# A change to a kernel

A Trainium2 kernel in Tile for eight cores. Each change is traced through the code before it is run; then its result is given, and at the end why.

## The inputs

From the reference program:

~~~python
kernel_name = 'mk_conv_attn_hybrid_d2_conv_nhwc384_r4_77bb5d'
~~~

The reference program's inputs, by name, type and shape, before any split over the cores:

~~~text
x: bfloat16 [8, 32, 32, 96]
L0_conv_Wg: bfloat16 [96, 8]
L0_conv_bg: bfloat16 [8]
L0_conv_W1: bfloat16 [8, 96, 384]
L0_conv_b1: bfloat16 [8, 384]
L0_conv_W2: bfloat16 [8, 384, 96]
L0_conv_b2: bfloat16 [8, 96]
L1_attn_w_attn: bfloat16 [288, 96]
L1_attn_b_attn: bfloat16 [288]
L1_attn_w_proj: bfloat16 [96, 96]
L1_attn_b_proj: bfloat16 [96]
L1_ffn_gate_w: bfloat16 [96, 4]
L1_ffn_gate_b: bfloat16 [4]
L1_ffn_w1: bfloat16 [4, 96, 384]
L1_ffn_b1: bfloat16 [4, 384]
L1_ffn_w2: bfloat16 [4, 384, 96]
L1_ffn_b2: bfloat16 [4, 96]
~~~

## The kernel

This version passes the check below.

~~~python
from concourse import bass, mybir
from concourse.masks import make_identity
from concourse.libnrt import PhysicalAddress, get_dma_mask_from_physical, logical_to_physical_core_id
BF = mybir.dt.bfloat16
F32 = mybir.dt.float32
ACTF = mybir.ActivationFunctionType
ALU = mybir.AluOpType
AX = mybir.AxisListType.X
ENG = mybir.EngineType
def input_shard_spec():
    return {"x": (("core_a", "core_b", "hbm"), None, None, None)}
def kernel(tc, ins, outs):
    nc = tc.nc
    out = outs[0]
    P = 128
    D = 96
    HID = 384
    C = 8
    NE0 = 8
    NE1 = 4
    H = 6
    ins = {k: v[tuple(slice(None) for _ in v.shape)] for k, v in ins.items()}
    out = out[tuple(slice(None) for _ in out.shape)]
    with (
        tc.tile_pool(name="w", bufs=1) as wp,
        tc.tile_pool(name="work", bufs=2) as work,
        tc.tile_pool(name="hbuf", bufs=6) as hp,
        tc.tile_pool(name="pbig", bufs=2, space=bass.MemoryType.PSUM) as pbig,
        tc.tile_pool(name="py", bufs=3, space=bass.MemoryType.PSUM) as py,
        tc.tile_pool(name="psm", bufs=1, space=bass.MemoryType.PSUM) as psm,
        tc.manual_schedule(engines={ENG.Activation, ENG.DVE}),
    ):
        def sm(shape, dt=F32, name="sm"):
            return psm.tile(shape, dt, tag="sm", name=name)
        def yb(shape, dt=F32, name="yb"):
            return py.tile(shape, dt, tag="yb", name=name)
        def mm(o, lhsT, rhs, start=True, stop=True, **kw):
            return nc.tensor.matmul(o, lhsT, rhs, start=start, stop=stop, **kw)
        def blockmask(nblk, per, name):
            t = wp.tile([nblk * per, nblk, D], BF, name=name)
            nc.gpsimd.memset(t[:].rearrange("p a b -> p (a b)").bitcast(F32), 1.0019378662109375)
            nc.gpsimd.affine_select(
                out=t[:], in_=t[:], compare_op=ALU.is_ge, fill=0.0, base=0,
                pattern=[[-per, nblk], [0, D]], channel_multiplier=1,
            )
            nc.gpsimd.affine_select(
                out=t[:], in_=t[:], compare_op=ALU.is_ge, fill=0.0, base=per - 1,
                pattern=[[per, nblk], [0, D]], channel_multiplier=-1,
            )
            return t
        def ones_rows(t, eng):
            eng.memset(t[D : t.shape[0], :].bitcast(F32), 1.0019378662109375)
        x_tok = wp.tile([P, C, D], BF, name="x_tok")
        xf = ins["x"].rearrange("b h w d -> (b h w) d")
        nc.sync.dma_start(out=x_tok[:, 0:4, :], in_=xf[0:512].rearrange("(p c) d -> p c d", c=4))
        nc.scalar.dma_start(
            out=x_tok[:, 4:8, :].rearrange("p (a c) d -> p a c d", a=2),
            in_=xf[512:1024].rearrange("(a p c) d -> p a c d", a=2, c=2),
        )
        w1 = wp.tile([P, NE0, HID], BF, name="w1")
        w1v = ins["L0_conv_W1"].rearrange("e d f -> d e f")
        ones = wp.tile([P, 1], BF, name="ones")
        nc.vector.memset(ones[:], 1.0)
        tbl = wp.tile([P, 1], BF, name="tbl")
        mhalf = wp.tile([P, 8], F32, name="mhalf")
        nc.vector.memset(mhalf[:], -0.5)
        g3 = wp.tile([D, 32, 3], F32, name="g3")
        nc.vector.memset(g3[:], 1.0 / 3072.0)
        nc.vector.memset(w1[D:P].rearrange("p e f -> p (e f)").bitcast(F32), 0.0)
        nc.scalar.dma_start(out=w1[D : D + 1, :, :], in_=ins["L0_conv_b1"].unsqueeze(0))
        wg0 = wp.tile([D + 1, NE0], BF, name="wg0")
        nc.scalar.dma_start(out=wg0[0:D, :], in_=ins["L0_conv_Wg"][:, :])
        nc.sync.dma_start(out=w1[0:D, 0:2, :], in_=w1v[:, 0:2, :])
        nc.scalar.dma_start(out=wg0[D : D + 1, :], in_=ins["L0_conv_bg"].unsqueeze(0))
        nc.scalar.activation(tbl[:], ones[:], ACTF.Gelu)
        w2 = wp.tile([P, NE0, 3, D], BF, name="w2")
        w2v = ins["L0_conv_W2"].rearrange("e (p g) o -> p e g o", g=3)
        nc.scalar.dma_start(out=w2[:, 0:4], in_=w2v[:, 0:4])
        nc.sync.dma_start(out=w1[0:D, 2:8, :], in_=w1v[:, 2:8, :])
        nc.sync.dma_start(out=w2[:, 4:8], in_=w2v[:, 4:8])
        wat = wp.tile([D, 4, D], BF, name="wat")
        nc.sync.dma_start(out=wat[:, 0:3, :], in_=ins["L1_attn_w_attn"].rearrange("(s r) d -> r s d", s=3))
        nc.sync.dma_start(out=wat[:, 3, :], in_=ins["L1_attn_w_proj"][:, :])
        b2r = wp.tile([C * NE0, D], BF, name="b2r")
        nc.sync.dma_start(
            out=b2r[:], in_=ins["L0_conv_b2"].unsqueeze(0).to_broadcast([C, NE0, D])
        )
        waT = wp.tile([D + 1, 4, D], BF, name="waT")
        nc.sync.dma_start(out=waT[D : D + 1, 0:3, :], in_=ins["L1_attn_b_attn"].rearrange("(o s r) -> o s r", o=1, s=3))
        nc.sync.dma_start(out=waT[D : D + 1, 3, :], in_=ins["L1_attn_b_proj"].unsqueeze(0))
        wg1 = wp.tile([D + 1, NE1], BF, name="wg1")
        nc.sync.dma_start(out=wg1[0:D, :], in_=ins["L1_ffn_gate_w"][:, :])
        nc.sync.dma_start(out=wg1[D : D + 1, :], in_=ins["L1_ffn_gate_b"].unsqueeze(0))
        xnT = wp.tile([P, C * P], BF, name="xnT")
        ones_rows(xnT, nc.vector)
        x2T = wp.tile([P, C * P], BF, name="x2T")
        f1 = wp.tile([P, NE1, HID], BF, name="f1")
        nc.vector.memset(f1[D:P].rearrange("p e f -> p (e f)").bitcast(F32), 0.0)
        nc.sync.dma_start(out=f1[0:D, :, :], in_=ins["L1_ffn_w1"].rearrange("e d f -> d e f"))
        nc.sync.dma_start(out=f1[D : D + 1, :, :], in_=ins["L1_ffn_b1"].unsqueeze(0))
        f2 = wp.tile([P, NE1, 3, D], BF, name="f2")
        nc.sync.dma_start(out=f2[:], in_=ins["L1_ffn_w2"].rearrange("e (p g) o -> p e g o", g=3))
        fb2r = wp.tile([4 * NE1, D], BF, name="fb2r")
        nc.sync.dma_start(
            out=fb2r[:], in_=ins["L1_ffn_b2"].unsqueeze(0).to_broadcast([4, NE1, D])
        )
        ones_rows(x2T, nc.vector)
        ident = wp.tile([P, P], BF, name="ident")
        make_identity(nc, ident[:])
        nc.gpsimd.affine_select(
            out=g3[:], in_=g3[:], compare_op=ALU.is_ge, fill=0.0, base=0,
            pattern=[[-3, 32], [0, 3]], channel_multiplier=1,
        )
        nc.gpsimd.affine_select(
            out=g3[:], in_=g3[:], compare_op=ALU.is_ge, fill=0.0, base=2,
            pattern=[[3, 32], [0, 3]], channel_multiplier=-1,
        )
        b2blk = blockmask(C, NE0, "b2blk")
        fb2blk = blockmask(4, NE1, "fb2blk")
        warm = yb([P, 512], F32, "warm")
        for _ in range(5):
            mm(warm[:], ones[:].to_broadcast([P, P]), ones[:].to_broadcast([P, 512]))
        gram = sm([D, D + 1], F32, "gram")
        for i in range(8):
            xc = x_tok[:, i, :]
            mm(gram[:, 0:D], xc, xc, start=(i == 0), stop=(i == 7), skip_group_check=True)
            mm(gram[:, D : D + 1], xc, ones[:], start=False, stop=(i == 7), skip_group_check=True)
        xT_ps = yb([D, C * P], BF, "xT_ps")
        for i in range(8):
            nc.tensor.transpose(xT_ps[:, i * P : (i + 1) * P], x_tok[:, i, :], ident[:])
        junk = work.tile([D, D], F32, name="junk")
        st = work.tile([D, 3], F32, name="st")
        nc.vector.scalar_tensor_tensor(
            out=junk[:], in0=gram[:, 0:D], scalar=1.0, in1=ident[0:D, 0:D],
            op0=ALU.mult, op1=ALU.mult, accum_out=st[:, 1:2],
        )
        nc.vector.tensor_copy(out=st[:, 0:1], in_=gram[:, D : D + 1])
        nc.vector.tensor_scalar(out=st[:, 2:3], in0=gram[:, D : D + 1], scalar1=-1.0, scalar2=None, op0=ALU.mult)
        gst_ps = sm([D, 3], F32, "gst_ps")
        mm(gst_ps[:], g3[:].rearrange("p a b -> p (a b)"), st[:])
        for _ in range(4):
            mm(warm[:], ones[:].to_broadcast([P, P]), ones[:].to_broadcast([P, 512]))
        gst = work.tile([D, 3], F32, name="gst")
        nc.vector.tensor_copy(out=gst[:], in_=gst_ps[:])
        gvar = work.tile([D, 2], F32, name="gvar")
        nc.vector.scalar_tensor_tensor(
            out=gvar[:, 0:1], in0=gst[:, 0:1], scalar=gst[:, 2:3], in1=gst[:, 1:2],
            op0=ALU.mult, op1=ALU.add,
        )
        nc.vector.tensor_scalar(
            out=gvar[:, 0:1], in0=gvar[:, 0:1], scalar1=0.0, scalar2=1e-5, op0=ALU.max, op1=ALU.add
        )
        nc.gpsimd.tensor_tensor(out=gvar[:, 1:2], in0=gvar[:, 0:1], in1=mhalf[:D, 0:1], op=ALU.pow)
        for hf in range(2):
            hs = slice(hf * 512, hf * 512 + 512)
            nc.vector.tensor_scalar(
                out=xnT[0:D, hs], in0=xT_ps[:, hs], scalar1=gst[:, 2:3], scalar2=gvar[:, 1:2],
                op0=ALU.add, op1=ALU.mult,
            )
        xlT = wp.tile([D + 1, C * P], BF, name="xlT")
        yT = wp.tile([D + 1, C * P], BF, name="yT")
        va = wp.tile([P, C, H, 17], BF, name="va")
        wqk = wp.tile([D + 1, 2, P], BF, name="wqk")
        cmask = wp.tile([P, P], BF, name="cmask")
        kz = wp.tile([P, H, C * P], BF, name="kz")
        ones_rows(xlT, nc.gpsimd)
        nc.gpsimd.memset(va[:, :, :, 16:17], 1.0)
        nc.gpsimd.memset(wqk[:], 0.0)
        nc.gpsimd.memset(wqk[D : D + 1, 1, 0 : 17 * H].rearrange("p (h d) -> p h d", d=17)[:, :, 0:1], 1.0)
        nc.gpsimd.memset(cmask[:], 1.0)
        nc.gpsimd.affine_select(
            out=cmask[:], in_=cmask[:], compare_op=ALU.is_ge, fill=0.0, base=0,
            pattern=[[1, P]], channel_multiplier=-1,
        )
        nc.gpsimd.memset(kz[:, 0:3].rearrange("p h t -> p (h t)").bitcast(F32), 0.0)
        nc.gpsimd.memset(kz[:, 3:6].rearrange("p h t -> p (h t)").bitcast(F32), 0.0)
        ones_rows(yT, nc.gpsimd)
        acc = wp.tile([P, C, D], F32, name="acc")
        o_sb = wp.tile([P, C, D], BF, name="o_sb")
        gates = {"f": wp.tile([P, C, NE1], F32, name="gf")}
        def top2(lg, nch, E, name):
            m1 = work.tile([P, nch], F32, name=name + "m1")
            nc.vector.tensor_reduce(out=m1[:], in_=lg[:], axis=AX, op=ALU.max)
            l2 = work.tile([P, nch, E], F32, name=name + "l2")
            nc.vector.tensor_tensor(
                out=l2[:], in0=lg[:], in1=m1[:].unsqueeze(2).to_broadcast([P, nch, E]), op=ALU.is_ge
            )
            nc.vector.scalar_tensor_tensor(
                out=l2[:], in0=l2[:], scalar=-3.0e38, in1=lg[:], op0=ALU.mult, op1=ALU.add
            )
            m2 = work.tile([P, nch], F32, name=name + "m2")
            nc.vector.tensor_reduce(out=m2[:], in_=l2[:], axis=AX, op=ALU.max)
            mask = work.tile([P, nch, E], F32, name=name + "mask")
            nc.vector.tensor_tensor(
                out=mask[:], in0=lg[:], in1=m2[:].unsqueeze(2).to_broadcast([P, nch, E]), op=ALU.is_ge
            )
            return m1, m2, mask
        def top2_steps(lg, nch, E, name):
            m1 = work.tile([P, nch], F32, name=name + "m1")
            nc.vector.tensor_reduce(out=m1[:], in_=lg[:], axis=AX, op=ALU.max)
            yield 1
            l2 = work.tile([P, nch, E], F32, name=name + "l2")
            nc.vector.tensor_tensor(
                out=l2[:], in0=lg[:], in1=m1[:].unsqueeze(2).to_broadcast([P, nch, E]), op=ALU.is_ge
            )
            nc.vector.scalar_tensor_tensor(
                out=l2[:], in0=l2[:], scalar=-3.0e38, in1=lg[:], op0=ALU.mult, op1=ALU.add
            )
            m2 = work.tile([P, nch], F32, name=name + "m2")
            nc.vector.tensor_reduce(out=m2[:], in_=l2[:], axis=AX, op=ALU.max)
            yield 1
            mask = work.tile([P, nch, E], F32, name=name + "mask")
            nc.vector.tensor_tensor(
                out=mask[:], in0=lg[:], in1=m2[:].unsqueeze(2).to_broadcast([P, nch, E]), op=ALU.is_ge
            )
            return m1, m2, mask
        def conv_gates():
            lp = sm([P, C, NE0], F32, "lp")
            for c in range(C):
                mm(lp[:, c, :], xnT[0 : D + 1, c * P : (c + 1) * P], wg0[:])
            lg = work.tile([P, C, NE0], F32, name="clg")
            nc.vector.tensor_copy(out=lg[:], in_=lp[:])
            m1, m2, mask = top2(lg, C, NE0, "c")
            s = work.tile([P, C], F32, name="cs")
            nc.vector.tensor_tensor(out=s[:], in0=m1[:], in1=m2[:], op=ALU.add)
            d = work.tile([P, C, NE0], F32, name="cd")
            nc.vector.scalar_tensor_tensor(
                out=d[:], in0=s[:].unsqueeze(2).to_broadcast([P, C, NE0]), scalar=-0.5, in1=lg[:],
                op0=ALU.mult, op1=ALU.add,
            )
            t = work.tile([P, C, NE0], F32, name="ct")
            nc.scalar.activation(t[:], d[:], ACTF.Tanh)
            nc.vector.tensor_scalar(out=t[:], in0=t[:], scalar1=0.5, scalar2=0.5, op0=ALU.mult, op1=ALU.add)
            g = work.tile([P, C, NE0], F32, name="cg")
            nc.vector.tensor_tensor(out=g[:], in0=t[:], in1=mask[:], op=ALU.mult)
            gates["c"] = g
        def conv_bias():
            g = gates["c"]
            gb = work.tile([P, C * NE0], BF, name="cgb")
            nc.vector.tensor_copy(out=gb[:], in_=g[:].rearrange("p c e -> p (c e)"))
            nc.vector.tensor_tensor(
                out=b2blk[:], in0=b2blk[:], in1=b2r[:].unsqueeze(1).to_broadcast([C * NE0, C, D]), op=ALU.mult
            )
            nc.vector.tensor_tensor(
                out=fb2blk[:], in0=fb2blk[:], in1=fb2r[:].unsqueeze(1).to_broadcast([4 * NE1, 4, D]), op=ALU.mult
            )
            yield 3
            gp = sm([C * NE0, P], BF, "gp")
            nc.tensor.transpose(gp[:], gb[:], ident[:])
            gT = work.tile([C * NE0, P], BF, name="cgT")
            nc.vector.tensor_copy(out=gT[:], in_=gp[:])
            yield 2
            for hf in range(2):
                ap = sm([P, 4, D], F32, "ap")
                mm(ap[:], gT[:], b2blk[:, hf * 4 : hf * 4 + 4, :])
                bc = wp.tile([P, 4, D], F32, name="bc%d" % hf)
                if hf == 0:
                    nc.vector.tensor_copy(out=bc[:], in_=ap[:])
                    nc.gpsimd.tensor_tensor(out=acc[:, 0:4], in0=acc[:, 0:4], in1=bc[:], op=ALU.add)
                else:
                    nc.vector.tensor_tensor(out=bc[:], in0=ap[:], in1=x_tok[:, 4:8], op=ALU.add)
                    gates["bc"] = bc
                yield 1
        def wprep():
            wtp = sm([D, 4, D], BF, "wtp")
            for s in range(4):
                nc.tensor.transpose(wtp[:, s, :], wat[:, s, :], ident[:D, :D])
            nc.vector.tensor_copy(out=waT[0:D], in_=wtp[:])
            wv = waT[:, 0:2, :].rearrange("p s (h d) -> p s h d", d=16)
            wo = wqk[:, :, 0 : 17 * H].rearrange("p s (h d) -> p s h d", d=17)
            nc.vector.tensor_scalar(
                out=wo[:, 0, :, 1:17], in0=wv[:, 0], scalar1=0.25, scalar2=None, op0=ALU.mult
            )
            nc.vector.tensor_copy(out=wo[:, 1, :, 1:17], in_=wv[:, 1])
            yield 1
        def layernorm(s0, n, dst, name, gaps):
            stt = work.tile([P, n, 6], F32, name=name + "st")
            mvv = work.tile([P, n, 2], F32, name=name + "mv")
            for c in range(n):
                nc.vector.bn_stats(out=stt[:, c, :], in_=acc[:, s0 + c, :])
                if c == 1 and n > 2:
                    yield 1
            for c in range(n):
                nc.vector.bn_aggr(out=mvv[:, c, :], in_=stt[:, c, :])
            ve = work.tile([P, n], F32, name=name + "ve")
            nc.vector.tensor_scalar(out=ve[:], in0=mvv[:, :, 1], scalar1=1e-5, scalar2=None, op0=ALU.add)
            rs = work.tile([P, n], F32, name=name + "rs")
            nc.gpsimd.tensor_tensor(out=rs[:], in0=ve[:], in1=mhalf[:, 0:n], op=ALU.pow)
            yield gaps[0]
            xn = work.tile([P, n, D], BF, name=name + "xn")
            for c in range(n):
                nc.vector.tensor_scalar(
                    out=xn[:, c, :], in0=acc[:, s0 + c, :], scalar1=mvv[:, c, 0:1], scalar2=rs[:, c : c + 1],
                    op0=ALU.subtract, op1=ALU.mult,
                )
                if c == 1 and n > 2:
                    yield 1
            yield gaps[1]
            tp = sm([D, n, P], BF, name + "tp")
            for c in range(n):
                nc.tensor.transpose(tp[:, c, :], xn[:, c, :], ident[:])
            nc.vector.tensor_copy(out=dst, in_=tp[:])
            yield gaps[2]
        qf = wp.tile([P, C * P], BF, name="qf")
        kf = wp.tile([17 * H, C * P], BF, name="kf")
        def qkv(c0, n, gaps):
            hs = slice(c0 * P, (c0 + n) * P)
            yield from layernorm(c0, n, xlT[0:D, hs].rearrange("d (p c) -> d c p", c=n), "l1", gaps)
            qp = sm([P, n * P], F32, "qp")
            mm(qp[:], wqk[:, 0, :], xlT[:, hs])
            nc.vector.tensor_copy(out=qf[:, hs], in_=qp[:])
            yield 1
            kp = sm([P, n * P], F32, "kp")
            mm(kp[:], wqk[:, 1, :], xlT[:, hs])
            nc.vector.tensor_copy(out=kf[:, hs], in_=kp[0 : 17 * H, :])
            for h in range(H):
                rs = slice(17 * h, 17 * h + 17)
                nc.sync.dma_start(out=kz[rs, h, hs], in_=kf[rs, hs])
            yield 1
            vp = sm([P, n, D], F32, "vp")
            for c in range(n):
                cc = c0 + c
                mm(vp[:, c, :], xlT[:, cc * P : (cc + 1) * P], waT[:, 2, :])
            nc.vector.tensor_copy(
                out=va[:, c0 : c0 + n, :, 0:16],
                in_=vp[:].rearrange("p c (h d) -> p c h d", h=H),
            )
            yield 1
        def moe_units(s0, n, E, xT, w1t, w2t, gkey, last):
            ts = slice(s0 * P, (s0 + n) * P)
            w = n * P
            per = 1024 // w
            cur = {}
            def make(t):
                items = [divmod(per * t + i, 3) for i in range(per)]
                def produce():
                    hps = pbig.tile([P, 1024], F32, tag="big", name="hps")
                    for i, (e, f) in enumerate(items):
                        wv = w1t[:, e, :].rearrange("p (q g) -> p g q", g=3)
                        mm(hps[:, i * w : i * w + w], wv[:, f, :], xT[:, ts])
                    h = hp.tile([P, 1024], BF, tag="h", name="h")
                    nc.scalar.activation(h[:], hps[:], ACTF.Gelu)
                    cur[t] = h
                def consume():
                    h = cur.pop(t)
                    g = gates[gkey]
                    for i, (e, f) in enumerate(items):
                        if f == 0:
                            cur["y"] = yb([P, n, D], F32, "y")
                        y = cur["y"]
                        for c in range(n):
                            mm(y[:, c, :], h[:, i * w + c * P : i * w + (c + 1) * P], w2t[:, e, f, :],
                               start=(f == 0 and c == 0), stop=(f == 2), skip_group_check=True)
                        if f < 2:
                            continue
                        an = acc[:, s0 : s0 + n]
                        if e < E - 1 and not (last and s0):
                            tmp = work.tile([P, n, D], F32, tag="tmp", bufs=4, name="tmp")
                            nc.vector.tensor_tensor(
                                out=tmp[:], in0=y[:],
                                in1=g[:, s0 : s0 + n, e : e + 1].to_broadcast([P, n, D]), op=ALU.mult,
                            )
                            src = an
                            if not last and e == 0:
                                src = x_tok[:, 0:4] if s0 == 0 else gates["bc"][:, s0 - 4 : s0 - 4 + n]
                            nc.gpsimd.tensor_tensor(out=an, in0=tmp[:], in1=src, op=ALU.add)
                            continue
                        dst = o_sb if last and e == E - 1 else acc
                        for c in range(n):
                            nc.vector.scalar_tensor_tensor(
                                out=dst[:, s0 + c, :], in0=y[:, c, :], scalar=g[:, s0 + c, e : e + 1],
                                in1=acc[:, s0 + c, :], op0=ALU.mult, op1=ALU.add,
                            )
                return produce, consume
            return [make(t) for t in range(E * 3 // per)]
        o_tiles = {}
        def att_units(c0, n, order):
            cur = {"first": True}
            units = []
            banks = []
            for js in order:
                for h in range(H):
                    for j in js:
                        q0 = max(c0, j)
                        w = (c0 + n - q0) * P
                        if not banks or banks[-1][0] + w > 512:
                            banks.append([0, []])
                        banks[-1][1].append((j, h, q0, w, banks[-1][0]))
                        banks[-1][0] += w
            def make(bb):
                total = sum(b[0] for b in bb)
                items = [(j, h, q0, w, o + 512 * i) for i, b in enumerate(bb) for (j, h, q0, w, o) in b[1]]
                assert all(b[0] == 512 for b in bb[:-1])
                key = (bb[0][1][0][0], bb[0][1][0][1], c0)
                def produce():
                    s_ps = pbig.tile([P, 1024], F32, tag="big", name="s_ps")
                    for j, h, q0, w, o in items:
                        mm(s_ps[:, o : o + w], kz[:, h, j * P : (j + 1) * P], qf[:, q0 * P : q0 * P + w])
                    p = hp.tile([P, 1024], BF, tag="h", name="p")
                    nc.scalar.activation(p[:, 0:total], s_ps[:, 0:total], ACTF.Exp)
                    cur[key] = p
                def consume():
                    p = cur.pop(key)
                    diag = [o for j, h, q0, w, o in items if j >= c0]
                    while diag:
                        k = 1
                        if len(diag) > 1:
                            d = diag[1] - diag[0]
                            while k < len(diag) and diag[k] - diag[k - 1] == d:
                                k += 1
                        if k > 1:
                            if d >= P and diag[0] + d * k <= 1024:
                                pv = p[:, diag[0] : diag[0] + d * k].rearrange("p (k d) -> p k d", d=d)[:, :, 0:P]
                            else:
                                k = 1
                        if k == 1:
                            pv = p[:, diag[0] : diag[0] + P].unsqueeze(1)
                        nc.vector.tensor_tensor(
                            out=pv, in0=pv, in1=cmask[:].unsqueeze(1).to_broadcast([P, k, P]), op=ALU.mult
                        )
                        diag = diag[k:]
                    if cur["first"]:
                        o_tiles[c0] = yb([P, n, H, 17], F32, "o_ps")
                    o_ps = o_tiles[c0]
                    for j, h, q0, w, o in items:
                        for c in reversed(range(q0, c0 + n)):
                            mm(o_ps[:, c - c0, h, :], p[:, o + (c - q0) * P : o + (c - q0 + 1) * P], va[:, j, h, :],
                               start=cur["first"], stop=(j == c), skip_group_check=True)
                            cur["first"] = False
                return produce, consume
            for i in range(0, len(banks), 2):
                units.append(make(banks[i : i + 2]))
            return units
        def att_finish(c0, n, gaps):
            ts = slice(c0 * P, (c0 + n) * P)
            sl = slice(c0, c0 + n)
            o_ps = o_tiles[c0]
            rden = work.tile([P, n, H], F32, name="rden")
            nc.vector.reciprocal(out=rden[:], in_=o_ps[:, :, :, 16])
            y = work.tile([P, n, D], BF, name="yn")
            nc.vector.tensor_tensor(
                out=y[:].rearrange("p c (h d) -> p c h d", h=H), in0=o_ps[:, :, :, 0:16],
                in1=rden[:].unsqueeze(3).to_broadcast([P, n, H, 16]), op=ALU.mult,
            )
            yield gaps[0]
            tp = sm([D, n * P], BF, "ytp")
            for c in range(n):
                nc.tensor.transpose(tp[:, c * P : (c + 1) * P], y[:, c, :], ident[:])
            nc.vector.tensor_copy(out=yT[0:D, ts], in_=tp[:])
            yield gaps[1]
            pp = sm([P, n, D], F32, "pp")
            yv = yT[:, ts].rearrange("d (p c) -> d c p", c=n)
            for c in range(n):
                mm(pp[:, c, :], yv[:, c, :], waT[:, 3, :])
            nc.vector.tensor_tensor(out=acc[:, sl], in0=acc[:, sl], in1=pp[:], op=ALU.add)
            yield from layernorm(
                c0, n, x2T[0:D, ts].rearrange("d (c p) -> d c p", c=n), "l2", gaps[2]
            )
        def ffn_gates(c0, n, gaps):
            sl = slice(c0, c0 + n)
            lp = sm([P, n, NE1], F32, "flg")
            for c in range(n):
                mm(lp[:, c, :], x2T[0 : D + 1, (c0 + c) * P : (c0 + c + 1) * P], wg1[:])
            lg = work.tile([P, n, NE1], F32, name="flgs")
            nc.vector.tensor_copy(out=lg[:], in_=lp[:])
            gen = top2_steps(lg, n, NE1, "f")
            m1, m2, mask = yield from gen
            d = work.tile([P, n, NE1], F32, name="fd")
            nc.vector.tensor_tensor(
                out=d[:], in0=lg[:], in1=m1[:].unsqueeze(2).to_broadcast([P, n, NE1]), op=ALU.subtract
            )
            yield gaps[0]
            t = work.tile([P, n, NE1], F32, name="ft")
            nc.scalar.activation(t[:], d[:], ACTF.Tanh, scale=0.5)
            yield gaps[1]
            den = work.tile([P, n, NE1], F32, name="fden")
            nc.vector.tensor_scalar(out=den[:], in0=t[:], scalar1=-1.0, scalar2=1.0, op0=ALU.mult, op1=ALU.add)
            nc.vector.reciprocal(out=den[:], in_=den[:])
            ex = work.tile([P, n, NE1], F32, name="fex")
            nc.vector.scalar_tensor_tensor(
                out=ex[:], in0=t[:], scalar=1.0, in1=den[:], op0=ALU.add, op1=ALU.mult
            )
            z = work.tile([P, n], F32, name="fz")
            nc.vector.tensor_reduce(out=z[:], in_=ex[:], axis=AX, op=ALU.add)
            yield gaps[2]
            g = work.tile([P, n, NE1], F32, name="fg")
            nc.vector.tensor_tensor(out=g[:], in0=ex[:], in1=mask[:], op=ALU.mult)
            sg = work.tile([P, n], F32, name="fs")
            nc.vector.tensor_reduce(out=sg[:], in_=g[:], axis=AX, op=ALU.add)
            nc.vector.scalar_tensor_tensor(
                out=sg[:], in0=z[:], scalar=1e-9, in1=sg[:], op0=ALU.mult, op1=ALU.add
            )
            nc.vector.reciprocal(out=sg[:], in_=sg[:])
            nc.vector.tensor_tensor(
                out=gates["f"][:, sl], in0=g[:], in1=sg[:].unsqueeze(2).to_broadcast([P, n, NE1]), op=ALU.mult
            )
            gb = work.tile([P, n * NE1], BF, name="fgb")
            nc.vector.tensor_copy(out=gb[:], in_=gates["f"][:, sl].rearrange("p c e -> p (c e)"))
            yield gaps[3]
            gp = sm([n * NE1, P], BF, "fgp")
            nc.tensor.transpose(gp[:], gb[:], ident[:])
            gt = work.tile([n * NE1, P], BF, name="fgT")
            nc.vector.tensor_copy(out=gt[:], in_=gp[:])
            yield 1
            ap = sm([P, n, D], F32, "fap")
            mm(ap[:], gt[:], fb2blk[0 : n * NE1, 0:n, :])
            nc.vector.tensor_tensor(out=acc[:, sl], in0=acc[:, sl], in1=ap[:], op=ALU.add)
            yield 1
        units = []
        starts = []
        for u in (
            moe_units(0, 4, NE0, xnT, w1, w2, "c", False),
            moe_units(4, 2, NE0, xnT, w1, w2, "c", False),
            moe_units(6, 2, NE0, xnT, w1, w2, "c", False),
            att_units(0, 4, [[0], [1, 3], [2]]),
            att_units(4, 2, [[0], [1], [2], [3], [4], [5]]),
            att_units(6, 2, [[0], [1], [2], [3], [4], [5], [6], [7]]),
            moe_units(0, 4, NE1, x2T, f1, f2, "f", True),
            moe_units(4, 2, NE1, x2T, f1, f2, "f", True),
            moe_units(6, 2, NE1, x2T, f1, f2, "f", True),
        ):
            starts.append(len(units))
            units += u
        n = len(units)
        starts.append(n)
        bg = [
            (3, conv_bias(), 11, None),
            (2, wprep(), 10, None),
            (starts[1], qkv(0, 4, [2, 2, 1]), starts[3], None),
            (starts[2], qkv(4, 2, [2, 1, 1]), starts[4], None),
            (starts[3], qkv(6, 2, [2, 1, 1]), starts[5], None),
            (starts[4], att_finish(0, 4, [1, 1, [2, 2, 1]]), starts[6], None),
            (starts[4], ffn_gates(0, 4, [1, 1, 1, 1]), starts[6], 5),
            (starts[5], att_finish(4, 2, [1, 1, [2, 1, 1]]), starts[7], None),
            (starts[5], ffn_gates(4, 2, [1, 1, 1, 1]), starts[7], 7),
            (starts[6] - 1, att_finish(6, 2, [1, 1, [2, 1, 1]]), starts[8], None),
            (starts[6], ffn_gates(6, 2, [1, 1, 1, 1]), starts[8] + 3, 9),
        ]
        skips = [0] * len(bg)
        done = set()
        LOOK = 3
        for u in range(LOOK):
            units[u][0]()
        conv_gates()
        for t in range(n):
            for i, b in enumerate(bg):
                if b[2] == t + LOOK:
                    for _ in b[1]:
                        pass
                    done.add(i)
            if t + LOOK < n:
                units[t + LOOK][0]()
            units[t][1]()
            budget = 2 if starts[3] <= t < starts[6] else 1
            for i, b in enumerate(bg):
                if b[0] <= t and i not in done and (b[3] is None or b[3] in done):
                    if skips[i] > 0:
                        skips[i] -= 1
                    elif budget:
                        budget -= 1
                        r = next(b[1], None)
                        if r is None:
                            done.add(i)
                        else:
                            skips[i] = r - 1
        every = wp.tile([P, 7, C, D], BF, name="every")
        ov = out.rearrange("r h w d -> r (h w) d")
        groups = [(0, 4), (4, 2), (6, 2)]
        with tc.collective(replica_groups=[list(range(8))], shared_outs=[every[:]], sems=3) as cc:
            for arm in tc.SwitchCoreId([ENG.Pool, ENG.SP], n=128):
                rank = arm.logical % 8
                base = arm.logical - rank
                phys0 = logical_to_physical_core_id(base, 0)
                if rank:
                    pa = PhysicalAddress.from_phys(phys0)
                    mask = get_dma_mask_from_physical(int(arm) % 128, phys0)
                    for k, (c0, n) in enumerate(groups):
                        cc.remote_dma(
                            every[:, rank - 1, c0 : c0 + n, :], o_sb[:, c0 : c0 + n, :], remote_sem=cc.sems[k],
                            pid=pa.pnc, routing_id=pa.rid, dma_engine_mask=mask,
                        )
                else:
                    cc.wait_entry_barrier(synchronizes=[every[:]])
                    total = sum(
                        bin(get_dma_mask_from_physical(logical_to_physical_core_id(base + r, 0), phys0)).count("1")
                        for r in range(1, 8)
                    )
                    for k, (c0, n) in enumerate(groups):
                        ts = slice(c0 * P, (c0 + n) * P)
                        nc.sync.dma_start(
                            out=ov[0, ts].rearrange("(p c) d -> p c d", c=n), in_=o_sb[:, c0 : c0 + n, :]
                        )
                        cc.wait_inc(cc.sems[k], total, acquire=[every[:, :, c0 : c0 + n, :]])
                        nc.sync.dma_start(
                            out=ov[1:8, ts].rearrange("r (p c) d -> p r c d", c=n), in_=every[:, :, c0 : c0 + n, :]
                        )
~~~

## The check

Each version is built for the chip and then run in the instruction-level simulator with its race detector on. The run must end, and the outputs must be finite and agree with the reference within bounds. A version can fail by a data race, a semaphore race, a deadlock, NaN or inf, wrong values, a read of memory that it has not written, or a refusal by the build. The simulator fills memory that was never written with NaN and refuses most reads of bytes that still belong to an earlier tile. Tile gives a tile its slot at its first write; tiles of one tag take their slots in the order in which the code first writes them, while other ready work may be reordered; a deadlock over slots is found when the kernel is built. The race detector takes semaphore waits and drains, with what follows from them, as order. Queue order serves between TensorE's matmuls and transposes, except in the row-tile case below; on another engine it does not order a compute instruction's write after an earlier compute instruction's read, whatever the distance. It also counts as data races, when nothing orders them, two engines on one PSUM bank and 32-partition quadrant, reads included; two matmuls from different row tiles of one tiling mode into one bank and quadrant; and two Pool instructions in which different Q7 cores both read or both write the same 16 partitions, the cores being counted from each operand's start partition. A wait on an engine's compute instruction covers its earlier compute instructions. Most reads of SBUF or PSUM bytes last written under another tensor's name are refused, padding included.

## Change 1, to the kernel above

~~~diff
--- before.py
+++ after.py
@@ -355,6 +355,14 @@
                             continue
                         an = acc[:, s0 : s0 + n]
                         if e < E - 1 and not (last and s0):
+                            if not last and e == E - 2:
+                                part = work.tile([P, n, D], F32, tag="part", bufs=2, name="part")
+                                nc.vector.tensor_tensor(
+                                    out=part[:], in0=y[:],
+                                    in1=g[:, s0 : s0 + n, e : e + 1].to_broadcast([P, n, D]), op=ALU.mult,
+                                )
+                                cur["part"] = part
+                                continue
                             tmp = work.tile([P, n, D], F32, tag="tmp", bufs=4, name="tmp")
                             nc.vector.tensor_tensor(
                                 out=tmp[:], in0=y[:],
@@ -364,6 +372,15 @@
                             if not last and e == 0:
                                 src = x_tok[:, 0:4] if s0 == 0 else gates["bc"][:, s0 - 4 : s0 - 4 + n]
                             nc.gpsimd.tensor_tensor(out=an, in0=tmp[:], in1=src, op=ALU.add)
+                            continue
+                        if not last:
+                            part = cur["part"]
+                            for c in range(n):
+                                nc.vector.scalar_tensor_tensor(
+                                    out=part[:, c, :], in0=y[:, c, :], scalar=g[:, s0 + c, e : e + 1],
+                                    in1=part[:, c, :], op0=ALU.mult, op1=ALU.add,
+                                )
+                            nc.vector.tensor_tensor(out=an, in0=an, in1=part[:], op=ALU.add)
                             continue
                         dst = o_sb if last and e == E - 1 else acc
                         for c in range(n):
@@ -526,9 +543,9 @@
         bg = [
             (3, conv_bias(), 11, None),
             (2, wprep(), 10, None),
-            (starts[1], qkv(0, 4, [2, 2, 1]), starts[3], None),
-            (starts[2], qkv(4, 2, [2, 1, 1]), starts[4], None),
-            (starts[3], qkv(6, 2, [2, 1, 1]), starts[5], None),
+            (starts[1], qkv(0, 4, [2, 1, 1]), starts[3], None),
+            (starts[2] + 2, qkv(4, 2, [2, 1, 1]), starts[4], None),
+            (starts[3] + 2, qkv(6, 2, [2, 1, 1]), starts[5], None),
             (starts[4], att_finish(0, 4, [1, 1, [2, 2, 1]]), starts[6], None),
             (starts[4], ffn_gates(0, 4, [1, 1, 1, 1]), starts[6], 5),
             (starts[5], att_finish(4, 2, [1, 1, [2, 1, 1]]), starts[7], None),
@@ -538,7 +555,7 @@
         ]
         skips = [0] * len(bg)
         done = set()
-        LOOK = 3
+        LOOK = 2
         for u in range(LOOK):
             units[u][0]()
         conv_gates()
@@ -551,13 +568,11 @@
             if t + LOOK < n:
                 units[t + LOOK][0]()
             units[t][1]()
-            budget = 2 if starts[3] <= t < starts[6] else 1
             for i, b in enumerate(bg):
                 if b[0] <= t and i not in done and (b[3] is None or b[3] in done):
                     if skips[i] > 0:
                         skips[i] -= 1
-                    elif budget:
-                        budget -= 1
+                    else:
                         r = next(b[1], None)
                         if r is None:
                             done.add(i)
~~~

### Trace

1. Hunks in order.
 - Hunk 1 (`consume`, e == E-2, not last): a new `part` tile, tag "part", bufs 2, [P, n, D] F32, written by VectorE from `y` and `g`; the GpSimd add is skipped.
 - Hunk 2 (`consume`, e == E-1, not last): VectorE folds `y` into `part`, then adds `part` into `acc`.
 - Hunk 3 (`bg`): `qkv(0,...)` gap 2 becomes 1; the `qkv` starts for chunks 4 and 6 move two trips later. The other rows keep their numbers, among them `(starts[8] + 3)` for `ffn_gates(6, 2, ...)`.
 - Hunk 4: `LOOK` 3 becomes 2.
 - Hunk 5: the budget is removed, so every ready background generator steps each trip.

2. Unit counts. Conv MoE: 24 items; w = 512 gives per = 2 and 12 units; w = 256 gives per = 4 and 6 units, twice. So starts[1..3] = 12, 18, 24. Attention (0,4): 6 + 6 + 3 = 15 banks, 8 units, starts[4] = 32. Attention (4,2): 15 + 2 = 17 banks, 9 units, starts[5] = 41. Attention (6,2): 21 + 2 = 23 banks, 12 units, starts[6] = 53. FFN: 12 items give 6, 3 and 3 units, so starts[7] = 59, starts[8] = 62, n = 65.

3. Hunk 1 and 2 values. For s0 = 0, e = 0 ends at t = 1 and writes `acc` from `x_tok`. e = 6 writes all of `part`, stores it in `cur["part"]`, and continues. e = 7 ends at t = 11 and finds `part` there. Sum: `acc` (e 0..5) + y6·g6 + y7·g7, the same terms as before in another order. Does the first read of `part` meet unwritten bytes? No: the e = 6 `tensor_tensor` covers [P, n, D] under that name.

4. Operands. `part` is SBUF; `y` is the single PSUM tensor input of each VectorE instruction, inside the limit of one that the Trainium skill's PSUM page gives. The final add reads two SBUF tensors both starting at partition 0, so no quadrant mismatch. Read-after-write on one engine needs a semaphore; these are ordinary Tile accesses outside any critical section, so dependencies are tracked. GpSimd's earlier writes to `acc` and the new VectorE read of `an` are a tracked cross-engine dependency too. Space: 2 x 1536 = 3072 bytes more per partition, small.

5. conv_bias, t = 3 to 9. With no budget: t = 3 returns 3, t = 6 returns 2, t = 8 adds `bc` into `acc[:, 0:4]`, and the deadline 11 forces the rest at t = 9. `gates["bc"]` is set at t = 9; its first read is in the units from t = 12. The add at t = 8 follows the `acc` write at t = 1. wprep runs at t = 2 and ends at t = 3, before any `wqk` use.

6. qkv. Chunk 0 steps at 12, 13, 15, 16, 17, 18, 19, 20 and ends at 21; unit 24 is produced at t = 22. Chunk 4 steps from 20 and ends at 27; unit 32 is produced at t = 30. Chunk 6 steps from 26 and ends at 33; unit 41 is produced at t = 39. Source `acc` slices are final at t = 11, 17 and 23. These moved starts hold.

7. Slots. Could several generators per trip tangle the single "sm" bank? Each `sm` tile is written and read inside one generator step, before the next `sm` tile is created, so each release precedes the next write in program order. LOOK = 2 keeps fewer "h" tiles live than before. No slot cycle appears.

8. Forced deadlines under LOOK = 2. The test is `if b[2] == t + LOOK`. For rows whose deadline is the first producing unit, the force lands just before that unit is produced, as it should. The last row has deadline starts[8] + 3 = 65, forced at t = 63. With LOOK = 3 it was t = 62, just before `units[62][1]()`. Does `ffn_gates(6,2)` finish by itself before t = 62?

9. Running it. `att_finish(6,2,[1,1,[2,1,1]])` starts at starts[6] - 1 = 52: t = 52 `rden`; 53 `ytp`; 54 `pp` and statistics, returning 2; 55 skipped; 56 `xn`; 57 `tp` into `x2T`; 58 returns None, so index 9 joins `done`. In the same sweep index 10 becomes ready. `ffn_gates(6,2)`: t = 58 `lp`, `lg`, `m1`; 59 `l2`, `m2`; 60 `mask`, `d`; 61 Tanh; 62 `den`, `ex`, `z`; the write `out=gates["f"][:, sl]` comes only in the next step, forced at t = 63.

10. The reader. At t = 62, `units[62][1]()` runs before that trip's background sweep. Its items are (0,0), (0,1), (0,2), (1,0). At (0,2), f = 2, last is true and s0 = 6, so `if e < E - 1 and not (last and s0)` is false, `if not last` is false, and `dst` is `acc`. The instruction takes `scalar=g[:, s0 + c, e : e + 1]` with g = `gates["f"]`, columns 6 and 7.

11. Who wrote those bytes? `gf` is created by `wp.tile([P, C, NE1], F32, name="gf")` with no memset. `ffn_gates(0,4)` wrote chunks 0..3 and `ffn_gates(4,2)` chunks 4..5. Chunks 6..7 have no writer until the code of t = 63. Can Tile place the later write first? It tracks dependencies in traced order, and VectorE is under `manual_schedule`, so the read stays ahead. The product would be NaN from unfilled memory, and it flows into `acc[:, 6:8]` and `o_sb`.

12. Other rows: `ffn_gates(0,4)` is forced at t = 51 at the latest, before consumption at 53; `ffn_gates(4,2)` at 57, before 59. x2T for unit 62 is ready at 57. Only the last row breaks.

13. Weighing. The new `part` arithmetic holds; no race or slot cycle was found. The read of `gf` chunks 6 and 7 at t = 62, one trip before their write, is certain on every schedule. The forecast is a failure by reading never-written memory; a report as NaN is the nearest alternative, since the bytes hold the NaN fill.

Verdict before the run: it reads memory that it has not written, or goes out of bounds (chance of passing: 3 in 100).

### Result

The version read memory that it had not written, or went out of bounds.

~~~text
concourse.bass_interp.WorkerFailure: Worker process crashed during simulation: 1 (exit code 1), 2 (exit code 1), 3 (exit code 1), 4 (exit code 1), 5 (exit code 1), 6 (exit code 1), 7 (exit code 1), 8 (exit code 1)
Worker 1 raised RuntimeError: Attempt to read data for sbuf tensor gf_242 (id: 38) accessed memory that's uninitialized
(The other workers' errors are in this exception's `raised`, and on stderr.)
~~~

## Trying a fix

Steps 8 to 11 found this: `gf_242` is the tile `gf`, whose columns 6 and 7 `units[62][1]()` reads at t = 62. The deadline `starts[8] + 3` was one trip late once `LOOK` became 2. A repair must place the `ffn_gates(6, 2)` write of `gf` columns 6 and 7 before that consumer; a deadline of `starts[8] + 2` does, keeping the shorter look-ahead.

~~~diff
--- before.py
+++ after.py
@@ -552,5 +552,5 @@
             (starts[5], ffn_gates(4, 2, [1, 1, 1, 1]), starts[7], 7),
             (starts[6] - 1, att_finish(6, 2, [1, 1, [2, 1, 1]]), starts[8], None),
-            (starts[6], ffn_gates(6, 2, [1, 1, 1, 1]), starts[8] + 3, 9),
+            (starts[6], ffn_gates(6, 2, [1, 1, 1, 1]), starts[8] + 2, 9),
         ]
         skips = [0] * len(bg)
~~~

The deadline is now 64, so `b[2] == t + LOOK` forces the generator at t = 62, ahead of `units[62][1]()`. All of `gf` and the bias add into `acc` then precede their reader. `att_finish(6, 2)` ended at t = 58, so `x2T` is ready. The forced steps use the `sm` tiles one after another, and no tile or space is added. What remains is a race or wrong value that the early stop hid; none shows in the recount. Chance of passing: 93 in 100.

The patched version passed the check.

The run confirms that the forced steps at t = 62 precede the reader, and that no second fault hid behind the early stop; the patched version was not run on a chip. The patch cures the fault. It gives up no part of the change, since the forced steps fall at the trip where the kernel before the change had its deadline. The part hunks, the moved starts and the removed budget passed together; none was tested alone.

## Why change 1 failed

The rule is that the code which writes a tile must be traced before the code which reads it: Tile tracks dependencies in traced order and cannot supply a writer that comes later. It rests on the loop's own order and on both results. Before the change, `starts[8] + 3` matched `LOOK = 3`, so the force ran ahead of `units[t][1]()`. A chip would be harmed (not run): the instruction order would scale expert 0's output by whatever SBUF held there.

The trace in hindsight. The forecast was right, by the real cause. Steps 8 to 11 decided it, and their trips hold when recounted. Step 11 rested partly on builder behaviour, that `manual_schedule` keeps the read ahead; the message bears that out. The result settles the doubt in step 13: the refusal comes at the read, before any NaN is reported. The patched version's pass supports steps 3 to 7, since the `part` tile, the moved starts and the removed budget stay in it.

To carry over. When a change alters a lookahead constant in a software-pipelined loop, recompute every deadline that has the old value folded in as a literal, and compare the trip that forces the producer with the trip of its first consumer.
